# A change to a kernel

A Trainium2 kernel in raw Bass. Each change is traced through the code before it is run; then its result is given, and at the end why.

## The inputs

From the reference program:

~~~python
kernel_name = 'mk_sandwich_d1_jaxref_r8_a41854'
_drawn_inputs = setup_inputs
def setup_inputs(seed: int=0):
    np.random.seed(seed)
    _w = jnp.asarray
    def _L0_attn_setup():
        import jax, jax.numpy as jnp
        import numpy as np
        from jax import lax
        D_MODEL = 128
        STATE_DIM = 64
        BATCH = 4
        SEQ_LEN = 1024
        def _cayley_eigenvalues(a_params, n):
            half = n // 2
            a_full = jnp.zeros((n,), dtype=a_params.dtype)
            a_full = a_full.at[1:half + 1].set(a_params)
            a_full = a_full.at[half + 1:].set(-a_params[::-1][:n - half - 1])
            a_hat = jnp.fft.fft(a_full)
            omega = jnp.imag(a_hat)
            ones = jnp.ones_like(omega)
            num = lax.complex(ones, -omega)
            den = lax.complex(ones, omega)
            return num / den
        key = jax.random.key(seed)
        k1, k2, k3, k4 = jax.random.split(key, 4)
        u = jax.random.normal(k1, (BATCH, SEQ_LEN, D_MODEL), dtype=jnp.float32)
        a_params = jax.random.normal(k2, (STATE_DIM // 2,), dtype=jnp.float32) * 0.1
        B_w = jax.random.normal(k3, (STATE_DIM, D_MODEL), dtype=jnp.float32) / np.sqrt(D_MODEL)
        C_w = jax.random.normal(k4, (D_MODEL, STATE_DIM), dtype=jnp.float32) / np.sqrt(STATE_DIM)
        D = jnp.ones((D_MODEL,), dtype=jnp.float32)
        return {'u': u, 'a_params': a_params, 'B_w': B_w, 'C_w': C_w, 'D': D}
    _L0_attn_in = _L0_attn_setup()
    def _L0_ffn_setup():
        import jax, jax.numpy as jnp
        import numpy as np
        B, S, H = (2, 128, 128)
        E, F = (8, 512)
        GATE_TEMP = 0.1
        key = jax.random.key(seed)
        ks = jax.random.split(key, 6)
        s_h = 1.0 / np.sqrt(H)
        s_f = 1.0 / np.sqrt(F)
        return {'hidden_states': jax.random.normal(ks[0], (B, S, H), dtype=jnp.float32), 'w_router': jax.random.normal(ks[1], (H, E), dtype=jnp.float32) * s_h, 'w_gating': jax.random.normal(ks[2], (H, E), dtype=jnp.float32) * s_h, 'w_gate': jax.random.normal(ks[3], (E, H, F), dtype=jnp.float32) * s_h, 'w_up': jax.random.normal(ks[4], (E, H, F), dtype=jnp.float32) * s_h, 'w_down': jax.random.normal(ks[5], (E, F, H), dtype=jnp.float32) * s_f}
    _L0_ffn_in = _L0_ffn_setup()
    _d = {'L0_attn_u': _L0_attn_in['u'], 'L0_attn_a_params': _L0_attn_in['a_params'], 'L0_attn_B_w': _L0_attn_in['B_w'], 'L0_attn_C_w': _L0_attn_in['C_w'], 'L0_attn_D': _L0_attn_in['D'], 'L0_ffn_w_router': _L0_ffn_in['w_router'], 'L0_ffn_w_gating': _L0_ffn_in['w_gating'], 'L0_ffn_w_gate': _L0_ffn_in['w_gate'], 'L0_ffn_w_up': _L0_ffn_in['w_up'], 'L0_ffn_w_down': _L0_ffn_in['w_down']}
    _x0 = _d['L0_attn_u']
    _d['L0_attn_u'] = jax.random.normal(jax.random.fold_in(jax.random.key(seed), 1), (16, 512, 128), dtype=_x0.dtype)
    del _x0
    return _d
def setup_inputs(seed=0):
    import zlib
    import numpy as np
    out = dict(_drawn_inputs(seed))
    spreads = {'L0_attn_D': (1.0, 0.2)}
    factors = {}
    for name, (base, spread) in spreads.items():
        noise = np.random.default_rng([zlib.crc32(name.encode()), seed]).standard_normal(out[name].shape)
        drawn = base * np.exp(spread * noise) if base else spread * noise
        out[name] = jnp.asarray(drawn.astype(out[name].dtype))
    for name, factor in factors.items():
        out[name] = (out[name] * factor).astype(out[name].dtype)
    return out
~~~

## The kernel

This version passes the check below. Parts that the changes do not touch are left out, as marked.

~~~python
from contextlib import ExitStack
import numpy as np
import concourse.bass as bass
from concourse import mybir
P = 128
NCHUNK, SEQ, D = 16, 512, 128
NT = SEQ // P
NS = 64
E, F = 8, 512
NB = F // P
UNITS = E * NB
WCOLS = 3 * F
LAG = 3
RING = 4
GATE_SHARP = 10.0
AHEAD = 4
PIECES = WCOLS // F
X_AT = {"load_x": 0, "stats_x": 4, "norm_x": 5, "scale_x_a": 8, "scale_x_b": 9, "block_x": 10, "hi_x": 16, "du": 17,
        "lo_x": 17, "bu": 18, "enter": 19, "scan": 21, "leave": 22, "hi_w": 24, "lo_w": 25, "c": 27, "y": 28, "block_y": 30}
Y_AT = {"stats_y": 6, "norm_y": 7, "z_a": 10, "z_b": 11, "residual": 12, "stats_x1": 14, "norm_x1": 15, "scale_x1_a": 18,
        "scale_x1_b": 19, "block_xe": 20, "hi_xe": 25, "lo_xe": 26, "logits": 28, "softmax": 29, "peak": 30, "silus": 31}
FIRST_X_AT = {"scale_x_a": 0, "scale_x_b": 1, "turn_x": 3, "hi_x": 4, "du": 4, "lo_x": 4, "bu": 6, "enter": 7, "scan": 7,
              "leave": 9, "hi_w": 10, "lo_w": 10, "c": 12, "y": 13}
FIRST_Y_AT = {"turn_y": 14, "stats_y": 14, "norm_y": 15, "z_a": 17, "z_b": 18, "residual": 19, "stats_x1": 20, "norm_x1": 21,
              "scale_x1_a": 24, "scale_x1_b": 25, "turn_xe": 26, "hi_xe": 27, "lo_xe": 27, "logits": 28, "softmax": 29,
              "peak": 30, "silus": 31}
SECOND_X_AT = {"stats_x": 5, "norm_x": 6, "scale_x_a": 9, "scale_x_b": 10, "block_x": 12, "hi_x": 18, "du": 19, "lo_x": 19,
               "bu": 20, "enter": 21, "scan": 22, "leave": 23, "hi_w": 25, "lo_w": 26, "c": 28, "y": 29, "block_y": 30}
OWN_AT = {"exps": 0, "products": 1, "weights": 2}
FIRST_OWN_AT = {"softmax": 1, "peak": 2, "silus": 3, "exps": 4, "products": 5, "weights": 6, "weigh": 10}
FIN_AT = {"fin_turn": 7, "fin_stats": 12, "fin_norm": 13, "fin_a": 21, "fin_b": 22, "fin_add": 23}
def stages(b):
    if b == 0:
        return [(1, FIRST_X_AT), (1, FIRST_Y_AT), (2, SECOND_X_AT)]
    return [(c, at) for c, at in ((b + 1, Y_AT), (b + 2, X_AT)) if c < NCHUNK]
LN_EPS = 1e-5
MIX_EPS = 1e-9
HALF = SEQ // 2
WARM = (7, 3)
LATE_SPLITS = (3, 4, 6, 8, 10, 12, 14, 16, 17, 18, 20, 22)
SMALL = 32
PROJ = P + D + 2 * E
STORED = 16 * (D // SMALL)
X1S = 3
POOL_LO = (1, 3)
def on_pool(k):
    return k % 4 in POOL_LO
N_POOL_LO = sum(on_pool(k) for k in range(UNITS))
N_DVE_LO = UNITS - N_POOL_LO
def lo_count(k):
    return sum(on_pool(j) == on_pool(k) for j in range(k + 1))
def build(nc, x_in, proj_in, a_in, sines_in, d_in, wgate_in, wup_in, wdown_in, out):
    f32, f32r = mybir.dt.float32, mybir.dt.float32r
    ALU, ACT, AX = mybir.AluOpType, mybir.ActivationFunctionType, mybir.AxisListType
# ... lines 55 to 57 left out
    out_dram = nc.dram_tensor("out_scratch", [SEQ, D], f32, kind="Internal").ap()
    cw_dram = nc.dram_tensor("cw_scratch", [2, E, SEQ], f32, kind="Internal").ap()
    xn_dram = nc.dram_tensor("xn_scratch", [D, SEQ], f32, kind="Internal").ap()
    y_dram = nc.dram_tensor("y_scratch", [SEQ, D], f32, kind="Internal").ap()
    xe_dram = nc.dram_tensor("xe_scratch", [D, SEQ], f32, kind="Internal").ap()
    with ExitStack() as ctx:
        def sb(name, shape, dt=f32):
            return ctx.enter_context(nc.sbuf_tensor(name, shape, dt))
        def ps(name):
            return ctx.enter_context(nc.psum_tensor(name, [P, SEQ], f32))
        def sem(name):
            return ctx.enter_context(nc.semaphore(name))
# ... lines 70 to 81 left out
        cw_b = sb("cw_b", [P, 4, SEQ])
        y_part = sb("y_part", [P, 2, SEQ])
        acc = sb("acc", [P, 2, SEQ])
        act_hi, act_lo = sb("act_hi", [P, SEQ], f32r), sb("act_lo", [P, SEQ], f32r)
        x_sb, xn = sb("x_sb", [P, 2, NT, D]), sb("xn", [P, NT, D])
        y_sb = sb("y_sb", [P, SEQ])
        v_sb, sum_sb = sb("v_sb", [P, SEQ]), sb("sum_sb", [P, SEQ])
        x1 = sb("x1", [P, X1S, NT, D])
        o_sb = sb("o_sb", [P, NT, D])
        acc_t, ffn = sb("acc_t", [P, SEQ]), sb("ffn", [P, NT, D])
        trig = sb("trig", [P, SEQ])
        mix_t, feat, y_tok = sb("mix_t", [P, SEQ]), sb("feat", [P, SEQ]), sb("y_tok", [P, NT, D])
        proj_hi, proj_lo = sb("proj_hi", [P, P + D], f32r), sb("proj_lo", [P, P + D], f32r)
        router = sb("router", [P, 2, 2 * E], f32r)
        minus = sb("minus", [P, P], f32r)
        a_col, sines = sb("a_col", [NS // 2, 1]), sb("sines", [NS // 2, P])
        d_col = sb("d_col", [P, 1])
        ang = sb("ang", [P, 8])
        low = sb("low", [P, 2, SMALL + 1])
        high = sb("high", [P, 2, 4])
        stats, mv = sb("stats", [P, NT, 6]), sb("mv", [P, NT, 2])
        var_eps, rstd, shift = sb("var_eps", [P, NT]), sb("rstd", [P, NT]), sb("shift", [P, NT])
        lg, e_neg, e_pos = (sb(n, [P, NT, 2, E]) for n in ("lg", "e_neg", "e_pos"))
        gmax, gsum = sb("gmax", [P, NT, 2]), sb("gsum", [P, NT, 2])
        pr, psum_, den = sb("pr", [P, NT, E]), sb("psum_", [P, NT]), sb("den", [P, NT])
# ... lines 107 to 112 left out
        m_ps = ps("m_ps")
        n_ps = ps("n_ps")
        angle_loaded, small_loaded, out_free = sem("angle_loaded"), sem("small_loaded"), sem("out_free")
        x_loaded = [sem("x_loaded0"), sem("x_loaded1")]
        w_loaded = [sem("w_loaded0"), sem("w_loaded1")]
        w_hi_done, w_lo_done = sem("w_hi_done"), sem("w_lo_done")
        const_ready = sem("const_ready")
        proj_split, omega_ready, trig_link, trig_ready = sem("proj_split"), sem("omega_ready"), sem("trig_link"), sem("trig_ready")
        cw_stored, cw_spread = sem("cw_stored"), [sem(f"cw_spread{i}") for i in range(4)]
        mix_link, stat_ready, norm_link, fin_stat, fin_norm = sem("mix_link"), sem("stat_ready"), sem("norm_link"), sem("fin_stat"), sem("fin_norm")
        soft_link = sem("soft_link")
        var_ready, rstd_ready = sem("var_ready"), sem("rstd_ready")
        xn_ready, xn_turned = sem("xn_ready"), sem("xn_turned")
        act_hi_ready, act_lo_ready, du_ready = sem("act_hi_ready"), sem("act_lo_ready"), sem("du_ready")
        bu_ready, w_ready, mixed_ready, y_ready = sem("bu_ready"), sem("w_ready"), sem("mixed_ready"), sem("y_ready")
        y_turned, shift_ready, z_ready, x1_ready = sem("y_turned"), sem("shift_ready"), sem("z_ready"), sem("x1_ready")
        x1_shift_ready = sem("x1_shift_ready")
        xe_turned, xe_hi_ready, xe_lo_ready = sem("xe_turned"), sem("xe_hi_ready"), sem("xe_lo_ready")
        logits_ready, raw_read, lg_ready, silus_ready = sem("logits_ready"), sem("raw_read"), sem("lg_ready"), sem("silus_ready")
        cw_ready, cw_t_ready, gate_scaled = sem("cw_ready"), sem("cw_t_ready"), sem("gate_scaled")
        x_stat, x_link, x_rstd, x1n_ready = sem("x_stat"), sem("x_link"), sem("x_rstd"), sem("x1n_ready")
        x_blocked, x_stored, xt_loaded = sem("x_blocked"), sem("x_stored"), sem("xt_loaded")
        y_blocked, y_stored, y_loaded = sem("y_blocked"), sem("y_stored"), sem("y_loaded")
        xe_blocked, xe_stored, xet_loaded = sem("xe_blocked"), sem("xe_stored"), sem("xet_loaded")
        xn_tile, z_tile, x1_tile, fin_tile = sem("xn_tile"), sem("z_tile"), sem("x1_tile"), sem("fin_tile")
        w_half, x_copied = sem("w_half"), sem("x_copied")
# ... lines 139 to 148 left out
        SOFT_LINKS, ADDS = 8, E - 1
        def for_chunks(body):
            for c in range(NCHUNK):
                body(c, c % 2, c == 0, c == NCHUNK - 1)
# ... lines 153 to 155 left out
            def load_x(c):
                if c >= 2:
                    sp.wait_ge(x1_ready, c - 1)
                sp.dma_start(x_sb[:, c % 2], x_tok[c]).then_inc(x_loaded[c % 2], 16)
# ... lines 160 to 169 left out
            def store_cw(c, par):
                sp.wait_ge(cw_t_ready, c + 1)
                sp.dma_start(cw_dram[par], cw_t[0:E, :]).then_inc(cw_stored, 16)
            def spread_cw(c, par, e, first):
                if e == 0:
                    sp.wait_ge(cw_stored, 16 * (c + 1))
                if not (first and e < 4):
                    sp.wait_ge(part_ready, E * c + e - 3)
                row = cw_dram[par, e:e + 1, :].broadcast_to([P, SEQ])
                sp.dma_start(cw_b[:, e % 4, :], row).then_inc(cw_spread[e % 4], 16)
            def to_tokens(dram, src, done):
                blocks = dram.rearrange("(b c) (a r) -> a c b r", c=SMALL, r=SMALL)
                for a in range(D // SMALL):
                    sp.dma_start(blocks[a], src[a * SMALL:(a + 1) * SMALL, :].rearrange("c (b r) -> c b r", r=SMALL)
                                 ).then_inc(done, 16)
            def to_features(dram, src, done):
                blocks = dram.rearrange("(a r) (j b c) -> b r j a c", r=SMALL, j=NT, c=SMALL)
                for b in range(P // SMALL):
                    sp.dma_start(blocks[b], src[b * SMALL:(b + 1) * SMALL, :].rearrange("r (j a c) -> r j a c", j=NT, c=SMALL)
                                 ).then_inc(done, 16)
            def store_fin(c):
                sp.wait_ge(fin_turned, c + 1)
                if c > 0:
                    sp.wait_ge(fin_loaded, 16 * c)
                to_tokens(out_dram, acc_t, fin_stored)
            def load_fin(c):
                sp.wait_ge(fin_stored, STORED * (c + 1))
                if c > 0:
                    sp.wait_ge(fin_z, c)
                sp.dma_start(ffn[:], out_dram.rearrange("(j p) d -> p j d", p=P)).then_inc(fin_loaded, 16)
            def store_x_blocks(c):
                sp.wait_ge(x_blocked, c - 1)
                if c > 2:
                    sp.wait_ge(xt_loaded, 16 * (c - 2))
                to_features(xn_dram, mix_t, x_stored)
# ... lines 205 to 212 left out
            def store_y_blocks(c):
                sp.wait_ge(y_blocked, c - 1)
                if c > 2:
                    sp.wait_ge(y_loaded, 16 * (c - 2))
                to_tokens(y_dram, mix_t, y_stored)
            def load_y_tok(c):
                sp.wait_ge(y_stored, STORED * (c - 1))
                sp.wait_ge(z_ready, c)
                sp.dma_start(y_tok[:], y_dram.rearrange("(j p) d -> p j d", p=P)).then_inc(y_loaded, 16)
            def store_xe_blocks(c):
                sp.wait_ge(xe_blocked, c - 1)
                if c > 2:
                    sp.wait_ge(xet_loaded, 16 * (c - 2))
                to_features(xe_dram, acc_t, xe_stored)
            def load_xe_feat(c):
                sp.wait_ge(xe_stored, STORED * (c - 1))
                if c + 1 < NCHUNK:
                    sp.wait_ge(act_lo_ready, 2 * c + 1)
                    sp.wait_ge(du_ready, c + 2)
                sp.dma_start(feat[:], xe_dram).then_inc(xet_loaded, 16)
            def store_out(c):
                sp.wait_ge(fin_ready, c + 1)
                sp.dma_start(out_tok[c], o_sb[:]).then_inc(out_free, 16)
# ... lines 236 to 279 left out
        def _(pe):
            def exact(dst, w_h, w_l, x_h, x_l, start=True, stop=True):
                nc.tensor.matmul(dst, w_h, x_h, start=start, stop=False)
                nc.tensor.matmul(dst, w_h, x_l, start=False, stop=False)
                return nc.tensor.matmul(dst, w_l, x_h, start=False, stop=stop)
            def turn(dst, src):
                for j in range(NT):
                    last = nc.tensor.transpose(dst[:, j * P:(j + 1) * P], src(j), ident[:])
                return last
            def make_lo(n):
# ... lines 290 to 294 left out
                nc.tensor.matmul(dst[:], ident[:], stage[:, e % 2, cols], start=True, stop=False)
                nc.tensor.matmul(dst[:], minus[:], w_hi[:, e, cols], start=False, stop=True).then_inc(lo_made, 1)
            def early_turn_x():
                pe.wait_ge(xn_ready, 1)
                turn(n_ps, lambda j: xn[:, j, :]).then_inc(xn_turned, 1)
            def early_bu():
                pe.wait_ge(small_loaded, 32)
                pe.wait_ge(trig_link, 1)
                pe.wait_ge(x_copied, 1)
                nc.tensor.matmul(m_ps[:], proj[:, 0:P], hid[:, 0, :], start=True, stop=True).then_inc(bu_ready, 1)
            def early_c():
                pe.wait_ge(w_half, 1)
                nc.tensor.matmul(m_ps[:, 0:HALF], proj[:, P:P + D], v_sb[:, 0:HALF], start=True,
                                 stop=True).then_inc(half_mixed, 1)
                pe.wait_ge(w_ready, 1)
                nc.tensor.matmul(g_ps[1][:, 0:HALF], proj[:, P:P + D], v_sb[:, HALF:], start=True,
                                 stop=True).then_inc(mixed_ready, 1)
            def early_turn_y():
                pe.wait_ge(y_half, 1)
                nc.tensor.transpose(n_ps[:, 0:P], y_sb[:, 0:P], ident[:])
                nc.tensor.transpose(n_ps[:, P:2 * P], y_sb[:, P:2 * P], ident[:]).then_inc(y_half_turned, 1)
                pe.wait_ge(y_ready, 1)
                nc.tensor.transpose(u_ps[1][:, 0:P], y_sb[:, 2 * P:3 * P], ident[:])
                nc.tensor.transpose(u_ps[1][:, P:2 * P], y_sb[:, 3 * P:], ident[:]).then_inc(y_turned, 1)
            def early_turn_xe():
                pe.wait_ge(xn_tile, 1)
                nc.tensor.transpose(n_ps[:, 0:P], xn[:, 0, :], ident[:])
                pe.wait_ge(xn_tile, 2)
                nc.tensor.transpose(n_ps[:, P:2 * P], xn[:, 1, :], ident[:]).then_inc(xe_half_turned, 1)
                pe.wait_ge(x1n_ready, 1)
                nc.tensor.transpose(u_ps[1][:, 0:P], xn[:, 2, :], ident[:])
                nc.tensor.transpose(u_ps[1][:, P:2 * P], xn[:, 3, :], ident[:]).then_inc(xe_turned, 1)
            def keep_warm(n):
                for i in range(n):
                    last = nc.tensor.matmul(y_ps[1][:, 0:2 * P].rearrange("p (a b) -> p a b", a=2), ident[:],
                                            ident[:].unsqueeze(1).broadcast_to([P, 2, P]), start=True, stop=True)
                return last
            def mix_bu(c):
                pe.wait_ge(y_ready, c)
                pe.wait_ge(act_hi_ready, 2 * c - 1)
                pe.wait_ge(act_lo_ready, 2 * c - 1)
                exact(m_ps[:], proj_hi[:, 0:P], proj_lo[:, 0:P], act_hi[:], act_lo[:]).then_inc(bu_ready, 1)
            def mix_c(c):
                pe.wait_ge(act_hi_ready, 2 * c)
                pe.wait_ge(act_lo_ready, 2 * c)
                exact(m_ps[:], proj_hi[:, P:P + D], proj_lo[:, P:P + D], act_hi[:], act_lo[:]).then_inc(mixed_ready, 1)
            def first_turn_x():
                pe.wait_ge(xn_ready, 2)
                pe.wait_ge(raw_read, 1)
                turn(n_ps, lambda j: xn[:, j, :]).then_inc(xn_turned, 1)
            def first_turn_y():
                pe.wait_ge(y_ready, 2)
                turn(n_ps, lambda j: y_sb[:, j * P:(j + 1) * P]).then_inc(y_turned, 1)
            def first_turn_xe():
                pe.wait_ge(x1n_ready, 2)
                turn(n_ps, lambda j: xn[:, j, :]).then_inc(xe_turned, 1)
            def mix_logits(c):
                pe.wait_ge(xe_hi_ready, c + 1)
# ... lines 353 to 356 left out
                nc.tensor.matmul(n_ps[0:2 * E, :], router[:, 0, :], xe_lo[:, c % 2, :], start=False,
                                 stop=True).then_inc(logits_ready, 1)
            def turn_out_last(c, par):
                pe.wait_ge(raw_read, c + 1)
                pe.wait_ge(end_half, 1)
                nc.tensor.transpose(n_ps[:, 0:P], acc[:, par, 0:P], ident[:])
                nc.tensor.transpose(n_ps[:, P:2 * P], acc[:, par, P:2 * P], ident[:]).then_inc(end_half_turned, 1)
                pe.wait_ge(part_added, ADDS * (c + 1))
                nc.tensor.transpose(m_ps[:, 0:P], acc[:, par, 2 * P:3 * P], ident[:])
                nc.tensor.transpose(g_ps[0][:, 0:P], acc[:, par, 3 * P:], ident[:]).then_inc(fin_turned, 1)
            def gate_up(c, par, k, first):
                e, b, buf = k // NB, k % NB, k % 2
# ... lines 369 to 373 left out
                for dst, off, used, done in ((g_ps[buf], 0, gate_ready, g_done), (u_ps[buf], F, hid_ready, u_done)):
# ... lines 375 to 377 left out
                    exact(dst[:], w_hi[:, e, cols], w_lo[:, e, cols], xe_hi[:, par, :],
                          xe_lo[:, par, :]).then_inc(done, 1)
            def down(c, k, first, last_unit=False):
                e, b = k // NB, k % NB
                pe.wait_ge(hi_ready, UNITS * c + k + 1)
# ... lines 383 to 394 left out
            pe.wait_ge(angle_loaded, 32)
            nc.tensor.matmul(m_ps[:, 0:1], sines[:], a_col[:], start=True, stop=True).then_inc(omega_ready, 1)
            pe.wait_ge(const_ready, 4)
            keep_warm(WARM[0])
# ... lines 399 to 441 left out
        def _(act):
            def round_piece(e, i):
                if i == 0:
                    act.wait_ge(w_loaded[e % 2], 48 * (e // 2 + 1))
                cols = slice(i * F, (i + 1) * F)
                nc.scalar.activation(w_hi[:, e, cols], stage[:, e % 2, cols], ACT.Copy).then_inc(w_hi_done, 1)
            def keep_lo(n):
                e, cols = n // PIECES, slice(n % PIECES * F, (n % PIECES + 1) * F)
                act.wait_ge(lo_made, n + 1)
                nc.scalar.activation(w_lo[:, e, cols], (g_ps[0], u_ps[0], y_ps[0])[n % 3][:], ACT.Copy).then_inc(w_lo_act, 1)
            def early_norm_x():
                act.wait_ge(x_shift, 1)
                for j in range(NT):
                    last = nc.scalar.activation(xn[:, j, :], x_sb[:, 0, j, :], ACT.Identity, bias=shift[:, j:j + 1],
                                                scale=rstd[:, j:j + 1])
                last.then_inc(xn_ready, 1)
            def early_copy_x():
                act.wait_ge(xn_turned, 1)
                nc.scalar.activation(hid[:, 0, :], n_ps[:], ACT.Copy).then_inc(x_copied, 1)
            def early_z():
                act.wait_ge(shift_ready, 1)
                for j in range(NT):
                    src = n_ps[:, j * P:(j + 1) * P] if j < NT // 2 else u_ps[1][:, (j - NT // 2) * P:(j - NT // 2 + 1) * P]
                    nc.scalar.activation(x1[:, 0, j, :], src, ACT.Identity, bias=shift[:, j:j + 1],
                                         scale=rstd[:, j:j + 1]).then_inc(z_tile if j < NT - 1 else z_ready, 1)
            def early_hi_xe():
                act.wait_ge(xe_half_turned, 1)
                nc.scalar.activation(xe_hi[:, 0, 0:HALF], n_ps[:, 0:HALF], ACT.Copy).then_inc(xe_half_hi, 1)
                act.wait_ge(xe_turned, 1)
                nc.scalar.activation(xe_hi[:, 0, HALF:], u_ps[1][:, 0:HALF], ACT.Copy).then_inc(xe_hi_ready, 1)
            def early_du():
                nc.scalar.activation(y_sb[:], n_ps[:], ACT.Copy, scale=d_col[:]).then_inc(du_ready, 1)
            def mix_scale_x(c, tiles):
                if tiles[0] == 0:
# ... lines 476 to 487 left out
            def mix_hi_x(c):
                if c == 1:
                    act.wait_ge(xn_turned, 2)
                else:
                    act.wait_ge(xt_loaded, 16 * (c - 1))
                act.wait_ge(mixed_ready, c)
                src = n_ps if c == 1 else feat
                nc.scalar.activation(act_hi[:], src[:], ACT.Copy).then_inc(act_hi_ready, 1)
            def mix_du(c):
                if c <= 2:
                    act.wait_ge(y_turned, c)
                else:
                    act.wait_ge(y_blocked, c - 2)
                src = n_ps if c == 1 else feat
                nc.scalar.activation(y_sb[:], src[:], ACT.Copy, scale=d_col[:]).then_inc(du_ready, 1)
            def mix_hi_w(c):
                act.wait_ge(w_ready, c + 1)
                nc.scalar.activation(act_hi[:], v_sb[:], ACT.Copy).then_inc(act_hi_ready, 1)
            def mix_z(c, tiles):
                if tiles[0] == 0:
                    act.wait_ge(shift_ready, c + 1)
                    if c >= X1S:
                        act.wait_ge(fin_ready, c - X1S + 1)
                for j in tiles:
                    src = n_ps[:, j * P:(j + 1) * P] if c == 1 else y_tok[:, j, :]
                    last = nc.scalar.activation(x1[:, c % X1S, j, :], src, ACT.Identity,
                                                bias=shift[:, j:j + 1], scale=rstd[:, j:j + 1])
                if tiles[-1] == NT - 1:
                    last.then_inc(z_ready, 1)
            def mix_scale_x1(c, tiles):
# ... lines 518 to 526 left out
            def mix_hi_xe(c):
                if c == 1:
                    act.wait_ge(xe_turned, 2)
                else:
                    act.wait_ge(xet_loaded, 16 * (c - 1))
                src = n_ps if c == 1 else feat
                nc.scalar.activation(xe_hi[:, c % 2, :], src[:], ACT.Copy).then_inc(xe_hi_ready, 1)
            def mix_silus(c):
                act.wait_ge(lg_ready, c + 1)
                nc.scalar.activation(e_neg[:], lg[:], ACT.Silu, bias=-1.0)
                nc.scalar.activation(e_pos[:], lg[:], ACT.Silu, bias=1.0, scale=-1.0).then_inc(silus_ready, 1)
# ... lines 538 to 546 left out
            def silu(c, k, first):
                act.wait_ge(g_done, UNITS * c + k + 1)
                if not (first and k < 2):
                    act.wait_ge(hid_ready, UNITS * c + k - 1)
                nc.scalar.activation(gate[:, k % 2, :], g_ps[k % 2][:], ACT.Silu).then_inc(gate_ready, 1)
            def hid_high(c, k, first):
                act.wait_ge(hid_ready, UNITS * c + k + 1)
                if not (first and k < RING):
                    act.wait_ge(down_done, UNITS * c + k + 1 - RING)
                nc.scalar.activation(hid_hi[:, k % RING, :], hid[:, k % RING, :], ACT.Copy).then_inc(hi_ready, 1)
            act.wait_ge(const_ready, 4)
            nc.scalar.activation(ang[:, 6:7], ident[:, 0:1], ACT.Silu)
            nc.scalar.activation(minus[:], ident[:], ACT.Copy, scale=-1.0).then_inc(minus_ready, 1)
            act.wait_ge(small_loaded, 32)
            nc.scalar.activation(proj[:, P + D + E:], proj[:, P + D + E:], ACT.Copy, scale=GATE_SHARP).then_inc(gate_scaled, 1)
            nc.scalar.activation(proj_hi[:], proj[:, 0:P + D], ACT.Copy)
            act.wait_ge(gate_scaled, 1)
            nc.scalar.activation(router[:, 0, :], proj[:, P + D:], ACT.Copy).then_inc(proj_split, 1)
            early_norm_x()
            round_piece(0, 0)
# ... lines 567 to 588 left out
            def body(c, par, first, last):
                for k in range(UNITS):
# ... lines 591 to 600 left out
                    for m, at in stages(c):
                        if k == at.get("z_a"):
                            mix_z(m, (0, 1))
                        if k == at.get("z_b"):
                            mix_z(m, (2, 3))
                        if k == at.get("scale_x_a"):
                            mix_scale_x(m, (0, 1))
                        if k == at.get("scale_x_b"):
                            mix_scale_x(m, (2, 3))
                        if k == at.get("hi_x"):
                            mix_hi_x(m)
                        if k == at.get("du"):
                            mix_du(m)
                        if k == at.get("hi_w"):
                            mix_hi_w(m)
                        if k == at.get("scale_x1_a"):
                            mix_scale_x1(m, (0, 1))
                        if k == at.get("scale_x1_b"):
                            mix_scale_x1(m, (2, 3))
                        if k == at.get("hi_xe"):
                            mix_hi_xe(m)
                        if k == at.get("silus"):
                            mix_silus(m)
                    if not first:
                        if k == FIN_AT["fin_a"]:
                            fin_scale(c - 1, (0, 1))
# ... lines 627 to 637 left out
        def _(dve):
            def measure(src, st, link):
                for j in range(NT):
                    last = nc.vector.bn_stats(st[:, j, :], src(j))
                last.then_inc(link, 1)
            def mean_var_1(st, m, ve, link, at):
                dve.wait_ge(link, at + 1)
                nc.vector.tensor_tensor(m[:], st[:, :, 1:3], st[:, :, 4:6], ALU.add)
                nc.vector.tensor_tensor(ve[:], st[:, :, 1], st[:, :, 4], ALU.subtract).then_inc(link, 1)
            def mean_var_2(m, ve, link, at):
                dve.wait_ge(link, at + 2)
                nc.vector.tensor_tensor(m[:], m[:], pair_mean[:], ALU.mult)
                nc.vector.scalar_tensor_tensor(out=ve[:], in0=ve[:], scalar=0.25, in1=ve[:], op0=ALU.mult,
                                               op1=ALU.mult).then_inc(link, 1)
            def mean_var_3(m, ve, link, at):
                dve.wait_ge(link, at + 3)
                return nc.vector.scalar_tensor_tensor(out=ve[:], in0=m[:, :, 1], scalar=LN_EPS, in1=ve[:],
                                                      op0=ALU.add, op1=ALU.add)
            def mean_var(st, m, ve, link, at):
                mean_var_1(st, m, ve, link, at)
                mean_var_2(m, ve, link, at)
                return mean_var_3(m, ve, link, at)
            def shifts(dst, m, r):
                return nc.vector.scalar_tensor_tensor(out=dst[:], in0=m[:, :, 0], scalar=-1.0, in1=r[:],
                                                      op0=ALU.mult, op1=ALU.mult)
            def mix_stats_x(c):
                dve.wait_ge(x_loaded[c % 2], 16 * (c // 2 + 1))
                if c == 0:
                    measure(lambda j: x_sb[:, 0, j, :], stats, mix_link)
                else:
                    measure(lambda j: x_sb[:, c % 2, j, :], stats3, x_stat)
            def early_var(n):
                mean_var(stats, mv, var_eps, mix_link, (0, 5, 8)[n - 1]).then_inc(var_ready, 1)
            def scan_link(c, n):
                return 3 + n if c == 0 else 11 + 2 * (c - 1) + n
            def early_shift_x():
                dve.wait_ge(rstd_ready, 1)
                shifts(shift, mv, rstd).then_inc(x_shift, 1)
            def block_x(c):
# ... lines 677 to 681 left out
                nc.vector.transpose(mix_t[:], xn[:].rearrange("p j d -> p (j d)")).then_inc(x_blocked, 1)
            def block_y(c):
                dve.wait_ge(y_ready, c + 1)
                dve.wait_ge(x_stored, STORED * (c - 1))
                nc.vector.transpose(mix_t[:], y_sb[:]).then_inc(y_blocked, 1)
            def block_xe(c):
                dve.wait_ge(x1n_ready, c + 1)
                dve.wait_ge(fin_stored, STORED * (c - 1))
                if c > 2:
                    dve.wait_ge(xe_stored, STORED * (c - 2))
                nc.vector.transpose(acc_t[:], xn[:].rearrange("p j d -> p (j d)")).then_inc(xe_blocked, 1)
            def mix_lo_x(c):
                dve.wait_ge(act_hi_ready, 2 * c - 1)
                if c == 1:
                    dve.wait_ge(du_ready, 2)
                src = n_ps if c == 1 else feat
                nc.vector.tensor_tensor(act_lo[:], src[:], act_hi[:].bitcast(f32), ALU.subtract).then_inc(act_lo_ready, 1)
            def mix_enter(c):
                dve.wait_ge(bu_ready, c + 1)
                if c == 1:
                    dve.wait_ge(cw_t_ready, 1)
                nc.vector.tensor_tensor(v_sb[:], m_ps[:], trig[:], ALU.mult).then_inc(mix_link, 1)
            def mix_scan(c):
                dve.wait_ge(mix_link, scan_link(c, 1))
                nc.vector.tensor_tensor_scan(sum_sb[:], v_sb[:], v_sb[:], 0.0, ALU.add, ALU.bypass).then_inc(mix_link, 1)
            def mix_leave(c):
                dve.wait_ge(mix_link, scan_link(c, 2))
                nc.vector.tensor_tensor(v_sb[:], sum_sb[:], trig[:], ALU.mult).then_inc(w_ready, 1)
            def mix_lo_w(c):
                dve.wait_ge(w_ready, c + 1)
                dve.wait_ge(act_hi_ready, 2 * c)
                nc.vector.tensor_tensor(act_lo[:], v_sb[:], act_hi[:].bitcast(f32), ALU.subtract).then_inc(act_lo_ready, 1)
            def mix_y(c):
                dve.wait_ge(mixed_ready, c + 1)
                nc.vector.tensor_tensor(y_sb[:], m_ps[:], y_sb[:], ALU.add).then_inc(y_ready, 1)
            def mix_stats_y(c):
                if c == 1:
                    dve.wait_ge(y_turned, 2)
                    measure(lambda j: n_ps[:, j * P:(j + 1) * P], stats, stat_ready)
                else:
                    dve.wait_ge(y_loaded, 16 * (c - 1))
                    measure(lambda j: y_tok[:, j, :], stats, stat_ready)
            def early_shift_y():
                dve.wait_ge(rstd_ready, 2)
                shifts(shift, mv, rstd).then_inc(shift_ready, 1)
            def mix_stats_x1(c):
                dve.wait_ge(x1_ready, c + 1)
                measure(lambda j: x1[:, c % X1S, j, :], stats, stat_ready)
            def early_shift_x1():
                dve.wait_ge(rstd_ready, 3)
                shifts(shift, mv, rstd).then_inc(x1_shift_ready, 1)
            def mix_lo_xe(c):
                dve.wait_ge(xe_hi_ready, c + 1)
                src = n_ps if c == 1 else feat
                nc.vector.tensor_tensor(xe_lo[:, c % 2, :], src[:], xe_hi[:, c % 2, :].bitcast(f32),
                                        ALU.subtract).then_inc(xe_lo_ready, 1)
            def groups(t):
                return t[:].rearrange("p j r e -> p (j r) e")
            def wide(t, n):
                return t.unsqueeze(2).broadcast_to([P, t.shape[1], n])
            def mix_softmax_in(c):
                dve.wait_ge(logits_ready, c + 1)
                for q in range(P // SMALL):
                    last = nc.vector.transpose(sum_sb[q * SMALL:(q + 1) * SMALL, 0:P], n_ps[0:SMALL, q * P:(q + 1) * P])
                last.then_inc(raw_read, 1)
                dve.wait_ge(raw_read, c + 1)
                parts = sum_sb[:, 0:P].rearrange("p (j h q) -> p j h q", h=2, q=2 * E)
                nc.vector.tensor_tensor(lg[:].rearrange("p j r e -> p j (r e)"), parts[:, :, 0, :], parts[:, :, 1, :],
                                        ALU.add).then_inc(soft_link, 1)
            def mix_peak(c):
                at, pair = SOFT_LINKS * c, "p j r -> p (j r)"
# ... lines 753 to 756 left out
                nc.vector.tensor_tensor(groups(lg), groups(lg), wide(gmax[:].rearrange(pair), E),
                                        ALU.subtract).then_inc(lg_ready, 1)
            def mix_exps(c):
                at = SOFT_LINKS * c + 2
# ... lines 761 to 797 left out
            def fin_stats(c):
                dve.wait_ge(fin_loaded, 16 * (c + 1))
                measure(lambda j: ffn[:, j, :], stats2, fin_stat)
# ... lines 801 to 807 left out
            def fin_mean_var_last():
                mean_var(stats2, mv2, var_eps2, fin_link, 0).then_inc(fin_var, 1)
            def fin_shifts_last():
                dve.wait_ge(fin_rstd, NCHUNK)
                shifts(shift2, mv2, rstd2).then_inc(fin_shift, 1)
# ... lines 813 to 822 left out
            def hid_low(c, k, first, last_unit=False):
                if on_pool(k) and not last_unit:
                    return
                dve.wait_ge(hi_ready, UNITS * c + k + 1)
                nc.vector.tensor_tensor(hid_lo[:, k % RING, :], hid[:, k % RING, :], hid_hi[:, k % RING, :].bitcast(f32),
                                        ALU.subtract).then_inc(lo_dve, 1)
# ... lines 829 to 836 left out
            def then(ins, *meanwhile):
                links[0] += 1
                ins.then_inc(trig_link, 1)
                for step in meanwhile:
                    step()
                dve.wait_ge(trig_link, links[0])
# ... lines 843 to 915 left out
            dve.wait_ge(mix_link, 5)
            nc.vector.tensor_tensor(v_sb[:, 0:HALF], sum_sb[:, 0:HALF], trig[:, 0:HALF], ALU.mult).then_inc(w_half, 1)
            nc.vector.tensor_tensor(v_sb[:, HALF:], sum_sb[:, HALF:], trig[:, HALF:], ALU.mult).then_inc(w_ready, 1)
            dve.wait_ge(du_ready, 1)
            dve.wait_ge(half_mixed, 1)
            nc.vector.tensor_tensor(y_sb[:, 0:HALF], m_ps[:, 0:HALF], y_sb[:, 0:HALF], ALU.add).then_inc(y_half, 1)
            dve.wait_ge(mixed_ready, 1)
            nc.vector.tensor_tensor(y_sb[:, HALF:], g_ps[1][:, 0:HALF], y_sb[:, HALF:], ALU.add).then_inc(y_ready, 1)
            dve.wait_ge(y_half_turned, 1)
            nc.vector.bn_stats(stats[:, 0, :], n_ps[:, 0:P])
# ... lines 926 to 932 left out
            for j in range(NT + 1):
                if j < NT:
# ... lines 935 to 938 left out
                    nc.vector.tensor_tensor(x1[:, 0, j, :], x_sb[:, 0, j, :], x1[:, 0, j, :],
                                            ALU.add).then_inc(x1_tile if j < NT - 1 else x1_ready, 1)
                if j > 0:
                    if j < NT:
# ... lines 943 to 952 left out
            dve.wait_ge(xe_half_hi, 1)
            nc.vector.tensor_tensor(xe_lo[:, 0, 0:HALF], n_ps[:, 0:HALF], xe_hi[:, 0, 0:HALF].bitcast(f32), ALU.subtract)
            dve.wait_ge(xe_hi_ready, 1)
            nc.vector.tensor_tensor(xe_lo[:, 0, HALF:], u_ps[1][:, 0:HALF], xe_hi[:, 0, HALF:].bitcast(f32),
                                    ALU.subtract).then_inc(xe_lo_ready, 1)
            def body(c, par, first, last):
                for k in range(UNITS):
                    hidden(c, k, first)
                    if k >= 1:
                        hid_low(c, k - 1, first)
                    elif not first:
                        hid_low(c - 1, UNITS - 1, False)
                    own = FIRST_OWN_AT if first else OWN_AT
                    if k == own.get("softmax"):
                        mix_softmax_in(0)
                    if k == own.get("peak"):
                        mix_peak(0)
                    if k == own["exps"]:
                        mix_exps(c)
                    if k == own["products"]:
                        mix_products(c)
                    if k == own["weights"]:
                        mix_weights(c)
                    if first and k == FIRST_OWN_AT["weigh"]:
                        weigh(0, 0, 0, True)
# ... lines 978 to 981 left out
                    for m, at in stages(c):
# ... lines 983 to 990 left out
                        if k == at.get("block_xe"):
                            block_xe(m)
                        if k == at.get("lo_xe"):
                            mix_lo_xe(m)
                        if k == at.get("lo_x"):
                            mix_lo_x(m)
                        if k == at.get("enter"):
                            mix_enter(m)
                        if k == at.get("scan"):
                            mix_scan(m)
                        if k == at.get("leave"):
                            mix_leave(m)
                        if k == at.get("lo_w"):
                            mix_lo_w(m)
                        if k == at.get("softmax"):
                            mix_softmax_in(m)
                        if k == at.get("peak"):
                            mix_peak(m)
                        if k == at.get("y"):
                            mix_y(m)
                        if k == at.get("block_y"):
                            block_y(m)
                    if not first:
                        if k == FIN_AT["fin_turn"]:
                            fin_turn(c - 1, 1 - par)
# ... lines 1016 to 1030 left out
            nc.vector.tensor_tensor(acc[:, end, 0:HALF], acc[:, end, 0:HALF], y_part[:, (E - 1) % 2, 0:HALF],
                                    ALU.add).then_inc(end_half, 1)
            dve.wait_ge(part_ready, E * NCHUNK)
            nc.vector.tensor_tensor(acc[:, end, HALF:], acc[:, end, HALF:], y_part[:, (E - 1) % 2, HALF:],
                                    ALU.add).then_inc(part_added, 1)
            fin_stats_last()
            fin_mean_var_last()
            fin_shifts_last()
            dve.wait_ge(out_free, 16 * NCHUNK)
            nc.vector.tensor_scalar(o_sb[:, NT - 1, :], g_ps[0][:, 0:P], mv2[:, NT - 1, 0:1], rstd2[:, NT - 1:NT],
                                    ALU.subtract, ALU.mult).then_inc(end_link, 1)
            for j in range(NT - 1):
                dve.wait_ge(fin_tile, j + 1)
# ... lines 1044 to 1051 left out
        def _(pool):
            def split_piece(e, i):
                pool.wait_ge(w_hi_done, PIECES * e + i + 1)
                cols = slice(i * F, (i + 1) * F)
                nc.gpsimd.tensor_tensor(w_lo[:, e, cols], stage[:, e % 2, cols], w_hi[:, e, cols].bitcast(f32),
                                        ALU.subtract).then_inc(w_lo_done, 1)
            def early_rstd(n):
                pool.wait_ge(var_ready, n)
                nc.gpsimd.tensor_tensor(rstd[:], var_eps[:], half[:], ALU.pow).then_inc(rstd_ready, 1)
            def moments(st, m, ve, link, at):
                nc.gpsimd.tensor_tensor(m[:], st[:, :, 1:3], st[:, :, 4:6], ALU.add)
                nc.gpsimd.tensor_tensor(ve[:], st[:, :, 1], st[:, :, 4], ALU.subtract).then_inc(link, 1)
                pool.wait_ge(link, at + 1)
                nc.gpsimd.tensor_tensor(m[:], m[:], minus_mean[:], ALU.mult)
                nc.gpsimd.tensor_tensor(ve[:], ve[:], ve[:], ALU.mult).then_inc(link, 1)
                pool.wait_ge(link, at + 2)
                nc.gpsimd.tensor_scalar(ve[:], ve[:], 0.25, LN_EPS, ALU.mult, ALU.add).then_inc(link, 1)
                pool.wait_ge(link, at + 3)
                nc.gpsimd.tensor_tensor(ve[:], ve[:], m[:, :, 1], ALU.add).then_inc(link, 1)
                pool.wait_ge(link, at + 4)
            def mix_norm_x(c):
                pool.wait_ge(x_stat, c)
                moments(stats3, mv3, var_eps3, x_link, 4 * (c - 1))
                nc.gpsimd.tensor_tensor(rstd3[:], var_eps3[:], half[:], ALU.pow).then_inc(x_rstd, 1)
                pool.wait_ge(x_rstd, c)
                nc.gpsimd.tensor_tensor(shift3[:], mv3[:, :, 0], rstd3[:], ALU.mult).then_inc(x_shift, 1)
            def mix_norm(c, n):
                pool.wait_ge(stat_ready, 2 * (c - 1) + n)
                moments(stats, mv, var_eps, norm_link, 8 * (c - 1) + 4 * (n - 1))
                nc.gpsimd.tensor_tensor(rstd[:], var_eps[:], half[:], ALU.pow).then_inc(rstd_ready, 1)
                pool.wait_ge(rstd_ready, 2 * c + n + 1)
                nc.gpsimd.tensor_tensor(shift[:], mv[:, :, 0], rstd[:],
                                        ALU.mult).then_inc(shift_ready if n == 1 else x1_shift_ready, 1)
            def mix_residual(c):
                pool.wait_ge(z_ready, c + 1)
                nc.gpsimd.tensor_tensor(x1[:, c % X1S], x_sb[:, c % 2], x1[:, c % X1S], ALU.add).then_inc(x1_ready, 1)
            def fin_norms(c):
                pool.wait_ge(fin_stat, c + 1)
                moments(stats2, mv2, var_eps2, fin_norm, 4 * c)
                nc.gpsimd.tensor_tensor(rstd2[:], var_eps2[:], half[:], ALU.pow).then_inc(fin_rstd, 1)
                pool.wait_ge(fin_rstd, c + 1)
                nc.gpsimd.tensor_tensor(shift2[:], mv2[:, :, 0], rstd2[:], ALU.mult).then_inc(fin_shift, 1)
            def fin_rsqrt_last():
                pool.wait_ge(fin_var, 1)
                nc.gpsimd.tensor_tensor(rstd2[:], var_eps2[:], half[:], ALU.pow).then_inc(fin_rstd, 1)
            def fin_residual(c, par):
                pool.wait_ge(fin_z, c + 1)
                nc.gpsimd.tensor_tensor(o_sb[:], x1[:, c % X1S], o_sb[:], ALU.add).then_inc(fin_ready, 1)
            def hid_low(c, k, first):
                if not on_pool(k):
                    return
                pool.wait_ge(hi_ready, UNITS * c + k + 1)
                nc.gpsimd.tensor_tensor(hid_lo[:, k % RING, :], hid[:, k % RING, :], hid_hi[:, k % RING, :].bitcast(f32),
                                        ALU.subtract).then_inc(lo_pool, 1)
            def add_part(c, par, e):
                pool.wait_ge(part_ready, E * c + e + 1)
                if e > 1:
                    pool.wait_ge(part_added, ADDS * c + e - 1)
                nc.gpsimd.tensor_tensor(acc[:, par, :], acc[:, par, :], y_part[:, e % 2, :], ALU.add).then_inc(part_added, 1)
            nc.gpsimd.memset(ident[:], 0.0).then_inc(const_ready, 1)
            pool.wait_ge(const_ready, 2)
            nc.gpsimd.affine_select(out=ident[:], in_=ident[:], compare_op=ALU.not_equal, fill=1.0, base=0,
                                    pattern=[[-1, P]], channel_multiplier=1).then_inc(const_ready, 2)
            early_rstd(1)
            pool.wait_ge(w_ready, 1)
            pool.wait_ge(proj_split, 1)
            nc.gpsimd.tensor_tensor(router[:, 1, :], proj[:, P + D:], router[:, 0, :].bitcast(f32), ALU.subtract)
            nc.gpsimd.tensor_tensor(proj_lo[:], proj[:, 0:P + D], proj_hi[:].bitcast(f32),
                                    ALU.subtract).then_inc(proj_split, 1)
            early_rstd(2)
            early_rstd(3)
            mix_norm_x(1)
            def body(c, par, first, last):
                for k in range(UNITS):
                    if k >= 1:
                        hid_low(c, k - 1, first)
                    elif not first:
                        hid_low(c - 1, UNITS - 1, False)
                    if k % NB == 0 and k >= 12:
                        add_part(c, par, k // NB - 2)
                    if k in (0, 4) and not first:
# ... lines 1133 to 1162 left out
def kernel(L0_attn_u, L0_attn_a_params, L0_attn_B_w, L0_attn_C_w, L0_attn_D, L0_ffn_w_router, L0_ffn_w_gating,
# ... lines 1164 to 1179 left out
    args = [nc.dram_tensor(n, a.shape, mybir.dt.from_np(a.dtype), kind="ExternalInput").ap() for n, a in arrays.items()]
    args.append(nc.dram_tensor("x_out", (NCHUNK, SEQ, D), mybir.dt.float32, kind="ExternalOutput").ap())
# ... lines 1182 to 1184 left out
~~~

## The check

Each version is built for the chip and then run in the instruction-level simulator with its race detector on. The run must end, and the outputs must be finite and agree with the reference within bounds. A version can fail by a data race, a semaphore race, a deadlock, NaN or inf, wrong values, a read of memory that it has not written, or a refusal by the build. The simulator fills memory that was never written with NaN and refuses most reads of bytes that still belong to an earlier tile. The race detector takes semaphore waits and drains, with what follows from them, as order. Queue order serves between TensorE's matmuls and transposes, except in the row-tile case below; on another engine it does not order a compute instruction's write after an earlier compute instruction's read, whatever the distance. It also counts as data races, when nothing orders them, two engines on one PSUM bank and 32-partition quadrant, reads included; two matmuls from different row tiles of one tiling mode into one bank and quadrant; and two Pool instructions in which different Q7 cores both read or both write the same 16 partitions, the cores being counted from each operand's start partition. A wait on an engine's compute instruction covers its earlier compute instructions. Most reads of SBUF or PSUM bytes last written under another tensor's name are refused, padding included.

## Change 1, to the kernel above

~~~diff
--- before.py
+++ after.py
@@ -16,16 +16,16 @@
 AHEAD = 4
 PIECES = WCOLS // F
 X_AT = {"load_x": 0, "stats_x": 4, "norm_x": 5, "scale_x_a": 8, "scale_x_b": 9, "block_x": 10, "hi_x": 16, "du": 17,
-        "lo_x": 17, "bu": 18, "enter": 19, "scan": 21, "leave": 22, "hi_w": 24, "lo_w": 25, "c": 27, "y": 28, "block_y": 30}
+        "lo_x": 17, "bu": 18, "enter": 19, "scan": 21, "leave": 22, "move_sines": 23, "fold": 23, "hi_w": 24, "lo_w": 25, "c": 27, "y": 28, "block_y": 30}
 Y_AT = {"stats_y": 6, "norm_y": 7, "z_a": 10, "z_b": 11, "residual": 12, "stats_x1": 14, "norm_x1": 15, "scale_x1_a": 18,
         "scale_x1_b": 19, "block_xe": 20, "hi_xe": 25, "lo_xe": 26, "logits": 28, "softmax": 29, "peak": 30, "silus": 31}
 FIRST_X_AT = {"scale_x_a": 0, "scale_x_b": 1, "turn_x": 3, "hi_x": 4, "du": 4, "lo_x": 4, "bu": 6, "enter": 7, "scan": 7,
-              "leave": 9, "hi_w": 10, "lo_w": 10, "c": 12, "y": 13}
+              "leave": 8, "move_sines": 9, "fold": 9, "hi_w": 10, "lo_w": 10, "c": 12, "y": 13}
 FIRST_Y_AT = {"turn_y": 14, "stats_y": 14, "norm_y": 15, "z_a": 17, "z_b": 18, "residual": 19, "stats_x1": 20, "norm_x1": 21,
               "scale_x1_a": 24, "scale_x1_b": 25, "turn_xe": 26, "hi_xe": 27, "lo_xe": 27, "logits": 28, "softmax": 29,
               "peak": 30, "silus": 31}
 SECOND_X_AT = {"stats_x": 5, "norm_x": 6, "scale_x_a": 9, "scale_x_b": 10, "block_x": 12, "hi_x": 18, "du": 19, "lo_x": 19,
-               "bu": 20, "enter": 21, "scan": 22, "leave": 23, "hi_w": 25, "lo_w": 26, "c": 28, "y": 29, "block_y": 30}
+               "bu": 20, "enter": 21, "scan": 22, "leave": 23, "move_sines": 24, "fold": 24, "hi_w": 25, "lo_w": 26, "c": 28, "y": 29, "block_y": 30}
 OWN_AT = {"exps": 0, "products": 1, "weights": 2}
 FIRST_OWN_AT = {"softmax": 1, "peak": 2, "silus": 3, "exps": 4, "products": 5, "weights": 6, "weigh": 10}
 FIN_AT = {"fin_turn": 7, "fin_stats": 12, "fin_norm": 13, "fin_a": 21, "fin_b": 22, "fin_add": 23}
@@ -91,6 +91,7 @@
         acc_t, ffn = sb("acc_t", [P, SEQ]), sb("ffn", [P, NT, D])
         trig = sb("trig", [P, SEQ])
         mix_t, feat, y_tok = sb("mix_t", [P, SEQ]), sb("feat", [P, SEQ]), sb("y_tok", [P, NT, D])
+        w_sin = sb("w_sin", [NS, SEQ])
         proj_hi, proj_lo = sb("proj_hi", [P, P + D], f32r), sb("proj_lo", [P, P + D], f32r)
         router = sb("router", [P, 2, 2 * E], f32r)
         minus = sb("minus", [P, P], f32r)
@@ -123,6 +124,7 @@
         soft_link = sem("soft_link")
         var_ready, rstd_ready = sem("var_ready"), sem("rstd_ready")
         xn_ready, xn_turned = sem("xn_ready"), sem("xn_turned")
+        parts_ready, sines_moved = sem("parts_ready"), sem("sines_moved")
         act_hi_ready, act_lo_ready, du_ready = sem("act_hi_ready"), sem("act_lo_ready"), sem("du_ready")
         bu_ready, w_ready, mixed_ready, y_ready = sem("bu_ready"), sem("w_ready"), sem("mixed_ready"), sem("y_ready")
         y_turned, shift_ready, z_ready, x1_ready = sem("y_turned"), sem("shift_ready"), sem("z_ready"), sem("x1_ready")
@@ -337,7 +339,9 @@
             def mix_c(c):
                 pe.wait_ge(act_hi_ready, 2 * c)
                 pe.wait_ge(act_lo_ready, 2 * c)
-                exact(m_ps[:], proj_hi[:, P:P + D], proj_lo[:, P:P + D], act_hi[:], act_lo[:]).then_inc(mixed_ready, 1)
+                nc.tensor.matmul(m_ps[:], proj_hi[:, P:P + D], act_hi[:], start=True, stop=False)
+                nc.tensor.matmul(m_ps[:], proj_lo[:, P:P + D], act_hi[:], start=False,
+                                 stop=True).then_inc(mixed_ready, 1)
             def first_turn_x():
                 pe.wait_ge(xn_ready, 2)
                 pe.wait_ge(raw_read, 1)
@@ -500,9 +504,12 @@
                     act.wait_ge(y_blocked, c - 2)
                 src = n_ps if c == 1 else feat
                 nc.scalar.activation(y_sb[:], src[:], ACT.Copy, scale=d_col[:]).then_inc(du_ready, 1)
+            def mix_move_sines(c):
+                act.wait_ge(parts_ready, c)
+                nc.scalar.activation(w_sin[:], m_ps[NS:P, :], ACT.Copy).then_inc(sines_moved, 1)
             def mix_hi_w(c):
                 act.wait_ge(w_ready, c + 1)
-                nc.scalar.activation(act_hi[:], v_sb[:], ACT.Copy).then_inc(act_hi_ready, 1)
+                nc.scalar.activation(act_hi[0:NS, :], v_sb[0:NS, :], ACT.Copy).then_inc(act_hi_ready, 1)
             def mix_z(c, tiles):
                 if tiles[0] == 0:
                     act.wait_ge(shift_ready, c + 1)
@@ -611,6 +618,8 @@
                             mix_hi_x(m)
                         if k == at.get("du"):
                             mix_du(m)
+                        if k == at.get("move_sines"):
+                            mix_move_sines(m)
                         if k == at.get("hi_w"):
                             mix_hi_w(m)
                         if k == at.get("scale_x1_a"):
@@ -706,11 +715,15 @@
                 nc.vector.tensor_tensor_scan(sum_sb[:], v_sb[:], v_sb[:], 0.0, ALU.add, ALU.bypass).then_inc(mix_link, 1)
             def mix_leave(c):
                 dve.wait_ge(mix_link, scan_link(c, 2))
-                nc.vector.tensor_tensor(v_sb[:], sum_sb[:], trig[:], ALU.mult).then_inc(w_ready, 1)
+                nc.vector.tensor_tensor(m_ps[:], sum_sb[:], trig[:], ALU.mult).then_inc(parts_ready, 1)
+            def mix_fold(c):
+                dve.wait_ge(sines_moved, c)
+                nc.vector.tensor_tensor(v_sb[0:NS, :], m_ps[0:NS, :], w_sin[:], ALU.add).then_inc(w_ready, 1)
             def mix_lo_w(c):
                 dve.wait_ge(w_ready, c + 1)
                 dve.wait_ge(act_hi_ready, 2 * c)
-                nc.vector.tensor_tensor(act_lo[:], v_sb[:], act_hi[:].bitcast(f32), ALU.subtract).then_inc(act_lo_ready, 1)
+                nc.vector.tensor_tensor(act_hi[NS:P, :], v_sb[0:NS, :], act_hi[0:NS, :].bitcast(f32),
+                                        ALU.subtract).then_inc(act_lo_ready, 1)
             def mix_y(c):
                 dve.wait_ge(mixed_ready, c + 1)
                 nc.vector.tensor_tensor(y_sb[:], m_ps[:], y_sb[:], ALU.add).then_inc(y_ready, 1)
@@ -962,6 +975,9 @@
                         hid_low(c, k - 1, first)
                     elif not first:
                         hid_low(c - 1, UNITS - 1, False)
+                    if first and k == 0:
+                        dve.wait_ge(proj_split, 2)
+                        nc.vector.memset(proj_lo[NS:P, P:P + D].bitcast(f32), 0.0)
                     own = FIRST_OWN_AT if first else OWN_AT
                     if k == own.get("softmax"):
                         mix_softmax_in(0)
@@ -1000,6 +1016,8 @@
                             mix_scan(m)
                         if k == at.get("leave"):
                             mix_leave(m)
+                        if k == at.get("fold"):
+                            mix_fold(m)
                         if k == at.get("lo_w"):
                             mix_lo_w(m)
                         if k == at.get("softmax"):
~~~

### Trace

1. Hunks in order.
- Tables: "move_sines" and "fold" are added (23 in X_AT, 9 in FIRST_X_AT, 24 in SECOND_X_AT). FIRST_X_AT "leave" moves from 9 to 8.
- New SBUF tensor `w_sin` [64, 512] f32.
- New semaphores `parts_ready` and `sines_moved`.
- `mix_c`: two matmuls into `m_ps`, `proj_hi` then `proj_lo` columns 128:256, both against `act_hi`.
- New ACT `mix_move_sines`: `m_ps[64:128]` into `w_sin`. `mix_hi_w` narrows to partitions 0:64.
- ACT dispatch of `mix_move_sines`.
- `mix_leave` writes `m_ps` and increments `parts_ready`. New `mix_fold` writes `v_sb[0:64]` and increments `w_ready`. `mix_lo_w` writes `act_hi[64:128]`.
- New DVE memset of `proj_lo[64:128, 128:256]` at body 0, k=0, after `proj_split >= 2`, with no increment.
- DVE dispatch of `mix_fold`.

2. Counts. `stages` gives X stages for m=1 and m=2 in body 0, then m=b+2 up to 15. `parts_ready` and `sines_moved` have no prologue increment, so chunk c brings each to c: 1, 2, 8 at m=8, 15 at the end. Both waits ask for c. `w_ready` is 1 after the prologue and `mix_fold(c)` makes it c+1, the value `mix_hi_w` and `mix_lo_w` wait for. `act_lo_ready` still gets two increments per chunk and `mixed_ready` one. Each new semaphore has a single incrementing engine, so no wait can be met by a foreign increment.

3. Deadlock? Body 0: DVE leave k=8, ACT move k=9, DVE fold k=9, ACT hi_w k=10, DVE lo_w k=10. In X_AT: 22, 23, 23, 24, 25. In SECOND_X_AT: 23, 24, 24, 25, 26. Each producer sits at the same k or earlier, and within DVE `fold` is dispatched before `lo_w`. At the shared k, ACT's move needs only the leave of k-1. Pool increments `proj_split` to 2 in its prologue after `w_ready >= 1` and `proj_split >= 1`, both of which are prologue events. The printed lines show no cycle. The PE body and `hidden` are left out.

4. Does `mix_leave` writing `m_ps` overtake `mix_enter`'s read or PE's write? `scan_link(1,1)` = 12 is the increment on enter and `scan_link(1,2)` = 13 the one on scan. Leave waits for 13, scan waited for 12, and enter waited `bu_ready >= c+1`. The write therefore follows both. It is f32, a 4-byte dtype, which PSUM writes from VectorE require.

5. Bank users of `m_ps` after leave. ACT reads partitions 64:128 after `parts_ready >= c`. DVE fold reads 0:64 after `sines_moved >= c`, which follows ACT's read. `mix_c` waits `act_lo_ready >= 2c`, set by `mix_lo_w`, which waited `w_ready >= c+1` from fold. The matmul write thus follows both reads. Its first matmul has `start=True`; by the Trainium skill, "PSUM — Partial Sum Buffer", this clears the written bits of the bank on the written quadrants, so the VectorE data is overwritten. For m=2, `cw_t_ready >= 1` was waited by DVE at enter(1), earlier in its queue. `mix_weights` is left out, so whether it uses `m_ps` cannot be seen.

6. `w_sin` and `v_sb`. Move(c+1) against fold(c)'s read: ACT waited `w_ready >= c+1` in `mix_hi_w(c)` before it. `w_sin` is fully written before its first read. Fold's write of `v_sb[0:64]` follows scan's read, because leave waited for link 13 and fold waits on the chain leave, move. Enter(c+1) rewrites `v_sb` after `bu_ready >= c+2`; `mix_bu(c+1)` waits `y_ready >= c+1`, which follows `mixed_ready` and both splits.

7. `act_hi`. `mix_hi_w` writes 0:64 and `mix_lo_w` writes 64:128; both follow `mix_bu`'s read through `bu_ready`, `mix_link`, `parts_ready`, `sines_moved` and `w_ready`. The next full write, `mix_hi_x(c+1)`, waits `mixed_ready >= c+1`, which covers `mix_c(c)` and through it `mix_lo_w(c)`. `mix_lo_x(c+1)` rewrites `act_lo` after `act_hi_ready >= 2c+1`, later than `mix_bu(c)`. These pairs are all ordered.

8. The memset. Pool's write of `proj_lo` carries the second `proj_split` increment, and DVE waits for it. Is PE's read in `mix_c(1)` ordered after the memset, which increments nothing? PE waits `act_lo_ready >= 2`, incremented by a later DVE compute instruction, and the check states that a wait on an engine's compute instruction covers its earlier compute instructions. `mix_bu` reads columns 0:128 only, disjoint from 128:256. The prologue's `early_c` reads `proj`, a different tensor.

9. Values. The old product contracts 128 rows of `v_sb` with `proj[:, 128:256]`. The new one computes hi_top·w_hi + hi_bottom·w_lo + lo_top·w_hi, with w = top half + bottom half and the bottom rows of `proj_lo` zero. This equals the old result only if rows 64:128 of that block repeat rows 0:64. `kernel` is left out, so this is unseen. The printed `mix_enter` and `mix_leave` multiply 128 partitions by the same `trig` with NS = 64 states, which matches cos(t)·Σcos·u + sin(t)·Σsin·u per state, summed through a repeated C. That is consistent with the fold. The dropped term is lo·lo, which `exact` also omits. Chunk 0 keeps its prologue path.

10. Operand legality. Fold has one PSUM input and one SBUF input, both starting at partition 0. `mix_lo_w` has two SBUF inputs, both at partition 0. The Trainium skill, "VectorE: DVE Perf Modes", states that the back end refuses differing start partitions of SBUF inputs, and that the hang needs inputs in different quadrants; neither condition is met. Its hold model tracks the output's start quadrant separately from the inputs'. Both partition shifts span 64 partitions from a quadrant boundary: ACT 64 to 0, DVE 0 to 64. The printed `mix_softmax_in` already shifts 32 partitions, which does not prove a shift of 64 legal. On that point the Trainium skill does not say.

11. Is the memset's output dtype a fault? It writes through `.bitcast(f32)` into an f32r tensor, and an f32r matmul in `mix_c` then reads those bytes. Every printed writer of an f32r matmul operand (`act_hi`, `act_lo`, `proj_lo`, `minus` and `router` among them) writes with f32r output, so that the engine rounds; `.bitcast(f32)` appears only on reads. This is the first f32-typed write into such an operand. The Trainium skill, "DMA: Bandwidth & Descriptors", treats f32r as a distinct destination type that needs a cast, and says nothing on engine writers. The value 0.0 is exact in either type, so the simulator's numbers are unaffected. The exposure is a build check that a producer of an f32r operand be f32r-typed. No printed line closes this question and none proves the refusal.

12. Space. `w_sin` adds 2048 bytes per partition. The weights alone take 2 × 8 × 1536 × 4 = 98,304 bytes, but lines 70 to 81 are left out and the total cannot be formed. Two semaphores are added to roughly a hundred.

13. Weighing. Every new access has a closing wait, the counts agree, and the arithmetic fits the printed structure. The riskiest ordered access is PE's read of the memset bytes, closed by `pe.wait_ge(act_lo_ready, 2 * c)`. The open risks all lie at the build and would be met first: the f32-typed memset into an f32r operand, then the 64-partition shifts, then space. None follows from a printed line or a stated rule, and the verdict cannot rest on unknown builder behaviour. The forecast is a pass, with a build refusal as a close alternative.

Verdict before the run: it passes the check (chance of passing: 57 in 100).

### Result

The version passed the check. It also gave the right result on a Trainium2 chip.

## Why change 1 passed

A near version failed with a data race:

~~~text
RaceCondition: Serialization hazard (Pool instruction with Q7 core 0 writing SBUF partitions 64-79 then Pool instruction with Q7 core 4 writing SBUF partitions 64-79): the earlier instruction is Pool instruction #11 and engine Pool is only synchronized with Pool instructions through #10 when the current instruction issues; two Q7 cores both reading, or both writing, the same 16 SBUF partitions at the same time can corrupt data and hang the Pool engine (seen on trn2 hardware). Make the Pool engine wait for the earlier instruction's completion before it issues the current one.
Earlier instruction:
[cut]
~~~

From that version to this one:

~~~diff
--- before.py
+++ after.py
@@ -125,5 +125,5 @@
         var_ready, rstd_ready = sem("var_ready"), sem("rstd_ready")
         xn_ready, xn_turned = sem("xn_ready"), sem("xn_turned")
-        parts_ready, sines_moved, lo_link = sem("parts_ready"), sem("sines_moved"), sem("lo_link")
+        parts_ready, sines_moved = sem("parts_ready"), sem("sines_moved")
         act_hi_ready, act_lo_ready, du_ready = sem("act_hi_ready"), sem("act_lo_ready"), sem("du_ready")
         bu_ready, w_ready, mixed_ready, y_ready = sem("bu_ready"), sem("w_ready"), sem("mixed_ready"), sem("y_ready")
@@ -976,4 +976,7 @@
                     elif not first:
                         hid_low(c - 1, UNITS - 1, False)
+                    if first and k == 0:
+                        dve.wait_ge(proj_split, 2)
+                        nc.vector.memset(proj_lo[NS:P, P:P + D].bitcast(f32), 0.0)
                     own = FIRST_OWN_AT if first else OWN_AT
                     if k == own.get("softmax"):
@@ -1133,7 +1136,5 @@
             nc.gpsimd.tensor_tensor(router[:, 1, :], proj[:, P + D:], router[:, 0, :].bitcast(f32), ALU.subtract)
             nc.gpsimd.tensor_tensor(proj_lo[:], proj[:, 0:P + D], proj_hi[:].bitcast(f32),
-                                    ALU.subtract).then_inc(lo_link, 1)
-            pool.wait_ge(lo_link, 1)
-            nc.gpsimd.memset(proj_lo[NS:P, P:P + D].bitcast(f32), 0.0).then_inc(proj_split, 1)
+                                    ALU.subtract).then_inc(proj_split, 1)
             early_rstd(2)
             early_rstd(3)
~~~

The most fragile new access is the zeroing of `proj_lo[NS:P, P:P + D]`. It must follow Pool's subtract into `proj_lo[:]` and precede the second matmul of `mix_c`. `dve.wait_ge(proj_split, 2)` gives the first order. `pe.wait_ge(act_lo_ready, 2 * c)` gives the second, since a later VectorE compute instruction makes that increment and the check lets such a wait cover earlier compute instructions.

The near version did the memset on Pool. It waited on `lo_link`, so the subtract had finished. The check and the message count Q7 cores from each operand's start partition: a memset starting at partition 64 has core 0 writing partitions 64-79. The next Pool instruction, likely the `pow` into `rstd[:]` in `early_rstd(2)` (the pair is cut from the message), writes 64-79 with core 4. Its only wait is on `var_ready`, and the message reports Pool synchronized only through the instruction before the memset, so that wait does not cover it. The tensors differ; the rule concerns partitions.

The Trainium skill, "GPSIMD Engine Reference", agrees that consecutive Pool instructions are no barrier between cores. The near version on a chip: not run. Here the surrounding printed Pool instructions start at partition 0, so each partition keeps one core.

The trace in hindsight. The forecast was right. Step 8 decided it, closing both sides of the memset; it did not remark that placing the memset on VectorE avoids the Pool core rule. Step 10 is false on one point: it says that the printed `mix_softmax_in` shifts 32 partitions. Its loop runs `q` from 0 to 3 and reads `n_ps[0:SMALL, ...]` into `sum_sb[q * SMALL:(q + 1) * SMALL, 0:P]`, so its shifts are 0, 32, 64 and 96, and a VectorE shift of 64 already stood in the passing kernel. The links 12 and 13, the counts up to 15, 2048 bytes and 98,304 bytes recompute. Steps 3, 5 and 12 rested on left-out lines, and step 9 on a guess that the C rows repeat in `kernel`; correct values bear that guess out. The build accepted the `.bitcast(f32)` memset, both 64-partition shifts and the space, and the chip run gave the right result, so the doubts of steps 10 to 12 are settled. Step 13 rated a refusal too high.

To carry over. When a change adds an instruction on a slice that starts above partition 0, check its engine. On Pool, the checker counts cores from the start partition, so a completion wait or an explicit drain must stand between it and any Pool instruction before or after it in which another core reads, or writes, the same 16 partitions likewise, even if the two touch different tensors.
